# A change to a kernel

A Trainium2 kernel in raw Bass. Each change is traced through the code before it is run; then its result is given, and at the end why.

## The inputs

From the reference program:

~~~python
kernel_name = 'mk_adj_resnorm_d1_adj_512_c69fc3'
_drawn_inputs = setup_inputs
def setup_inputs(seed: int = 0):
    np.random.seed(seed)
    _w = jnp.asarray
    def _rec_inputs():
        import jax
        import jax.numpy as jnp
        _gk = jax.random.key(seed)
        x = -0.0002928 + 1 * jax.random.normal(jax.random.fold_in(_gk, 1), (8, 2048, 512), jnp.float32)
        _w = (1.0 + jnp.arange(2048, dtype=jnp.float32)) ** -0.5
        _w = _w / _w.mean()
        _pij = jnp.clip(0.00390625 * _w[:, None] * _w[None, :], 0.0, 1.0)
        _a = jax.random.uniform(jax.random.fold_in(_gk, 2), (8, 2048, 2048)) < _pij
        adj = _a.astype(jnp.int32)
        return x, adj
    x, adj = _rec_inputs()
    def _L0_gnn_setup():
        import jax, jax.numpy as jnp
        import numpy as np
        ALPHA = 0.2
        K_NUM = 16
        NEG_INF = -9000000000000000.0
        key = jax.random.key(seed)
        k1, k2, k3, k4 = jax.random.split(key, 4)
        B, N, F_in, F_out = (4, 2048, 512, 512)
        h = jax.random.normal(k1, (B, N, F_in), dtype=jnp.float32)
        adj = jax.random.randint(k2, (B, N, N), 0, 2, dtype=jnp.int32)
        def xavier(k, shape, gain=1.414):
            fan_in, fan_out = (shape[0], shape[1])
            bound = gain * np.sqrt(6.0 / (fan_in + fan_out))
            return jax.random.uniform(k, shape, jnp.float32, -bound, bound)
        W = xavier(k3, (F_in, F_out))
        a = xavier(k4, (2 * F_out, 1))
        return {'h': h, 'adj': adj, 'W': W, 'a': a}
    _L0_gnn_all = _L0_gnn_setup()
    _L0_gnn_in = {k: v for k, v in _L0_gnn_all.items() if k in ('W', 'a', )}
    del _L0_gnn_all
    return {
        "x": x,
        "adj": adj,
        "L0_gnn_W": _L0_gnn_in["W"],
        "L0_gnn_a": _L0_gnn_in["a"],
    }
def setup_inputs(seed=0):
    import zlib
    import numpy as np
    out = dict(_drawn_inputs(seed))
    spreads = {}
    factors = {}
    for name, (base, spread) in spreads.items():
        noise = np.random.default_rng([zlib.crc32(name.encode()), seed]).standard_normal(out[name].shape)
        drawn = base * np.exp(spread * noise) if base else spread * noise
        out[name] = jnp.asarray(drawn.astype(out[name].dtype))
    for name, factor in factors.items():
        out[name] = (out[name] * factor).astype(out[name].dtype)
    return out
~~~

## The kernel

This version passes the check below. Parts that the changes do not touch are left out, as marked.

~~~python
# ... lines 1 to 3 stand in the diff
P = 128
FP32 = mybir.dt.float32
FP16 = mybir.dt.float16
I32 = mybir.dt.int32
ALU = mybir.AluOpType
ACT = mybir.ActivationFunctionType
AX = mybir.AxisListType
LRELU_SLOPE = 0.2
LN_EPS = 1e-5
D_SCALE = 2.0 ** -60
# ... lines 14 to 29 stand in the diff
    T = N // P
    CT = 4
    FT = F // P
    HT = T // 2
    NTILE = B * T
    CW = CT * P
    assert FT == CT and N % CW == 0
    x_rows = x.rearrange("b n f -> (b n) f")
    adj_rows = adj.rearrange("b i j -> (b i) j")
    out_rows = out.rearrange("b n f -> (b n) f")
    x_feat = x.rearrange("b (t p) (k f) -> b k p t f", p=P, k=FT)
    w_tiles = w.rearrange("(t p) n -> p t n", p=P)
    a_rows = a.rearrange("(k n) u -> u k n", k=2)
    ctx = ExitStack()
    with ctx:
        def sb(name, shape, dt):
            return ctx.enter_context(nc.sbuf_tensor(name, shape, dt))
        def pb(name, shape, dt):
            return ctx.enter_context(nc.psum_tensor(name, shape, dt))
        def sem(name):
            return ctx.enter_context(nc.semaphore(name))
# ... lines 51 to 65 stand in the diff
        wa_row = sb("wa_row", [P, 2, F], FP32)
        d_row = sb("d_row", [P, N], FP32)
# ... lines 68 to 75 stand in the diff
        neg_s_next = sb("neg_s_next", [P, T], FP32)
        d_next = sb("d_next", [P, T], FP32)
        xmax_next = sb("xmax_next", [P, T], FP32)
# ... lines 79 to 85 stand in the diff
        exp_bias = sb("exp_bias", [P, 2, 2], FP32)
        neg_z = sb("neg_z", [P, 2], FP32)
        neg_m = sb("neg_m", [P, 2], FP32)
        thr_base = sb("thr_base", [P, 2], FP32)
        thr = sb("thr", [P, 2], FP32)
        z_sum = sb("z_sum", [P, 2], FP32)
        z_inv = sb("z_inv", [P, 2], FP32)
        h_scale = sb("h_scale", [P, T], FP32)
        stats = sb("stats", [P, 2, 6], FP32)
        mean_var = sb("mean_var", [P, 2, 2], FP32)
# ... lines 96 to 113 stand in the diff
        s_ready = sem("s_ready")
        x_exp_done, x_scale_ready = sem("x_exp_done"), sem("x_scale_ready")
        unscale_ready = sem("unscale_ready")
        v_ready, top8_ready, row_scale_ready = sem("v_ready"), sem("top8_ready"), sem("row_scale_ready")
        neg_z_ready, neg_m_ready = sem("neg_z_ready"), sem("neg_m_ready")
        rest_ready, top16_ready = sem("rest_ready"), sem("top16_ready")
        thr_base_ready, thr_ready = sem("thr_base_ready"), sem("thr_ready")
        bias_ready, e_joined, e_selected = sem("bias_ready"), sem("e_joined"), sem("e_selected")
        z_inv_ready, h_scale_ready = sem("z_inv_ready"), sem("h_scale_ready")
# ... lines 123 to 139 stand in the diff
        block = ctx.enter_context(nc.Block())
# ... lines 141 to 146 stand in the diff
            dot_tiles.append(list(range(at, at + n)))
# ... lines 148 to 154 stand in the diff
            with engine.Fori(1, B - 1) as b:
                for t in range(T):
                    step(b, t, lambda lag: True, True)
            for t in range(T):
                step(B - 1, t, lambda lag: True, False)
            for t in range(drain):
                step(B, t, lambda lag, t=t: t < lag, False)
        @block.sync
        def _(sp):
            def load_adj(g, slot):
                sp.dma_start(adj_t[:, slot, :], adj_rows[bass.ds(g * P, P), :]).then_inc(adj_in[slot], 16)
            def load_x_dot(b, t, n):
                if not isinstance(n, int) or n >= 2:
                    sp.wait_ge(x_dot_done, n - 1)
                sp.dma_start(x_dot[:, t % 2, :], x_rows[bass.ds((b * T + t) * P, P), :]).then_inc(x_dot_in[t % 2], 16)
            sp.dma_start(e_t[:, 0, :].rearrange("p (t n) -> p t n", t=FT), w_tiles).then_inc(w_in, 16)
            sp.dma_start(e_t[:, 1, 0:2 * F].rearrange("p (k n) -> p k n", k=2),
                         a_rows.to_broadcast([P, 2, F])).then_inc(a_in, 16)
            sp.wait_ge(w_dot_done, 2 * FT)
            with nc.allow_non_contiguous_dma(reason="1024 words once"):
                for k in range(2):
                    sp.dma_start(wa_scratch[k, :].rearrange("(t p) -> p t", p=P),
                                 wa_col[:, k, :]).then_inc(wa_out, 16)
            for t in range(2):
                load_x_dot(0, t, t)
                load_adj(t, t)
            sp.wait_ge(wa_out, 32)
            sp.dma_start(wa_row[:, :, :], wa_scratch.rearrange("(u k) n -> u k n", u=1)
                         .to_broadcast([P, 2, F])).then_inc(wa_in, 16)
            for t in range(2, T):
                load_x_dot(0, t, t)
            def exchange_d_out(b):
                sp.wait_ge(x_dot_done, (b + 1) * T)
                with nc.allow_non_contiguous_dma(reason="2048 words a batch"):
                    sp.dma_start(d_scratch[bass.ds(b, 1), :].rearrange("u (t p) -> p (u t)", p=P),
                                 d_next[:, :]).then_inc(d_out, 16)
            def exchange_d_in(b):
                sp.wait_ge(d_out, 16 * (b + 1))
                sp.dma_start(d_row[:, :], d_scratch[bass.ds(b, 1), :].to_broadcast([P, N])).then_inc(d_row_in, 16)
            exchange_d_out(0)
            exchange_d_in(0)
            def step(b, t, has, more):
                g = b * T + t
# ... lines 198 to 231 stand in the diff
        @block.vector
        def _(dve):
            def exponent_scale(exp_tile, max_ap, max_ready, max_count, exp_done, count, done):
                dve.wait_ge(max_ready, max_count)
                nc.vector.tensor_scalar(exp_tile[:, 0:1], max_ap.bitcast(I32), EXP_MASK, None,
                                        ALU.bitwise_and).then_inc(exp_done, 1)
                dve.wait_ge(exp_done, count + 1)
                nc.vector.tensor_scalar(exp_tile[:, 0:1], exp_tile[:, 0:1], float((TOP_EXP + 1) * EXP_ONE), None,
                                        ALU.max).then_inc(exp_done, 1)
                dve.wait_ge(exp_done, count + 2)
                nc.vector.tensor_scalar(exp_tile[:, 2:3], exp_tile[:, 0:1], float(-TOP_EXP * EXP_ONE), None,
                                        ALU.add).then_inc(exp_done, 1)
                nc.vector.tensor_scalar(exp_tile[:, 1:2], exp_tile[:, 0:1], -1.0,
                                        float((254 + TOP_EXP) * EXP_ONE), ALU.mult, ALU.add).then_inc(done, 1)
            w_f = e_t[:, 0, :].rearrange("p (t n) -> p t n", t=FT)
            a_f = e_t[:, 1, 0:2 * F].rearrange("p (k n) -> p k n", k=2)
            dve.wait_ge(w_in, 16)
            dve.wait_ge(a_in, 16)
            for k, factor in enumerate((-1.0, D_SCALE)):
# ... lines 251 to 257 stand in the diff
                                    apply_absolute_value=True).then_inc(w_max_done, 1)
            def dots(b, i):
                slot = i % 2
                dve.wait_ge(x_dot_in[slot], 16 * (b * (T // 2) + i // 2 + 1))
                nc.vector.tensor_reduce(xmax_next[:, i:i + 1], x_dot[:, slot, :], axis=AX.X, op=ALU.max,
# ... lines 263 to 272 stand in the diff
                dve.wait_ge(x_dot_done, (b + 1) * T)
                nc.vector.tensor_reduce(x_max[:, 0:1], xmax_next[:, :], axis=AX.X,
                                        op=ALU.max).then_inc(x_red_done, 1)
            exponent_scale(w_exp, w_max[:, 1:2], w_max_all, 1, w_exp_done, 0, w_exp_done)
            dve.wait_ge(w_hi_done, 1)
            nc.vector.scalar_tensor_tensor(out=w_lo[:, :, :].rearrange("p t n -> p (t n)"), in0=e_t[:, 0, :],
                                           scalar=w_exp[:, 1:2].bitcast(FP32),
                                           in1=w_hi[:, :, :].rearrange("p t n -> p (t n)"),
                                           op0=ALU.mult, op1=ALU.subtract).then_inc(w_lo_done, 1)
            dve.wait_ge(wa_in, 16)
            for i in range(T):
                dots(0, i)
            reduce_x_max(0)
            def step(b, t, has, more):
                g = b * T + t
                slot = t % 2
                last = (t - 1) % 2
                if has(0):
                    if t == 0:
                        dve.wait_ge(x_dot_done, (b + 1) * T)
# ... lines 293 to 300 stand in the diff
                    if has(2):
                        dve.wait_ge(e_selected, g - 1)
                    nc.vector.scalar_tensor_tensor(out=v_t[:, slot, :], in0=adj_t[:, slot, :], scalar=0.5,
                                                   in1=d_row[:, :], op0=ALU.subtract,
                                                   op1=ALU.min).then_inc(v_ready, 1)
                    wait_apart(dve, v_ready, g + 1)
                    nc.vector.max(top[:, slot, 0:8], v_t[:, slot, :]).then_inc(top8_ready, 1)
                    dve.wait_ge(top8_ready, g + 1)
                    nc.vector.tensor_scalar(row_scale[:, slot, 0:1], top[:, slot, 0:1], NO_NEIGHBOUR, -1.0 / D_SCALE,
                                            ALU.is_ge, ALU.mult)
                    nc.vector.tensor_scalar(row_scale[:, slot, 1:2], top[:, slot, 0:1], NO_NEIGHBOUR, 1.0 / D_SCALE,
                                            ALU.is_ge, ALU.mult)
                    nc.vector.tensor_scalar(row_scale[:, slot, 2:3], top[:, slot, 0:1], NO_NEIGHBOUR,
# ... lines 314 to 319 stand in the diff
                                                   in1=adj_t[:, last, :].bitcast(FP32), op0=ALU.mult, op1=ALU.max,
                                                   accum_out=z_sum[:, last:last + 1]).then_inc(e_joined, 1)
                if has(0) and more:
                    for i in dot_tiles[t][:1]:
                        dots(b + 1, i)
                if has(0):
                    dve.wait_ge(row_scale_ready, g + 1)
                    if t == 0:
                        dve.wait_ge(s_ready, b + 1)
                    nc.vector.scalar_tensor_tensor(out=neg_z[:, slot:slot + 1], in0=top[:, slot, 0:1],
                                                   scalar=row_scale[:, slot, 0:1], in1=neg_s[:, t:t + 1],
                                                   op0=ALU.mult, op1=ALU.add).then_inc(neg_z_ready, 1)
                if has(LAG_STATS) and (has(0) or t < LAG_STATS):
# ... lines 333 to 355 stand in the diff
                if has(0) and t == 1:
                    exponent_scale(x_exp, x_max[:, 1:2], x_max_all, b + 1, x_exp_done, 3 * b, x_scale_ready)
                if has(LAG_SELECT):
                    dve.wait_ge(e_joined, g)
                    dve.wait_ge(thr_ready, g)
                    nc.vector.reciprocal(z_inv[:, last:last + 1], z_sum[:, last:last + 1]).then_inc(z_inv_ready, 1)
                    nc.vector.scalar_tensor_tensor(out=e_t[:, last, :], in0=v_t[:, last, :],
                                                   scalar=thr[:, last:last + 1], in1=e_t[:, last, :],
                                                   op0=ALU.is_ge, op1=ALU.mult).then_inc(e_selected, 1)
# ... lines 365 to 371 stand in the diff
                    dve.wait_ge(z_inv_ready, g)
                    nc.vector.tensor_scalar(h_scale[:, (t - 1) % T:(t - 1) % T + 1], z_inv[:, last:last + 1],
                                            unscale[:, 0:1], None, ALU.mult).then_inc(h_scale_ready, 1)
                if has(0):
                    nc.vector.match_replace(out=adj_t[:, slot, :].bitcast(FP32), in_to_replace=top[:, slot, 0:8],
                                            in_values=v_t[:, slot, :], imm_value=FAR).then_inc(rest_ready, 1)
                    wait_apart(dve, rest_ready, g + 1)
                    nc.vector.max(top[:, slot, 8:16], adj_t[:, slot, :].bitcast(FP32)).then_inc(top16_ready, 1)
                    dve.wait_ge(top16_ready, g + 1)
                    nc.vector.scalar_tensor_tensor(out=thr[:, slot:slot + 1], in0=top[:, slot, 15:16],
                                                   scalar=NO_NEIGHBOUR, in1=thr_base[:, slot:slot + 1],
# ... lines 383 to 389 stand in the diff
            act.wait_ge(w_exp_done, 4)
            nc.scalar.activation(w_hi[:, :, :].rearrange("p t n -> p (t n)"), e_t[:, 0, :], ACT.Copy,
                                 scale=w_exp[:, 1:2].bitcast(FP32)).then_inc(w_hi_done, 1)
            def step(b, t, has, more):
                g = b * T + t
# ... lines 395 to 412 stand in the diff
                    act.wait_ge(y_done, q + 1)
                    if has(LAG_Y + 2):
                        act.wait_ge(y_lo_done, q - 1)
                    nc.scalar.activation(y_f[:, tq % 2, :], y_ps[tq % 2][:, :], ACT.Copy, scale=Y_SCALE)
                    if has(LAG_Y + 2 * CT) and tq % CT == 0:
                        act.wait_ge(h_done, q - CT)
                    nc.scalar.activation(y_hi[:, (tq // CT) % 2, tq % CT, :], y_ps[tq % 2][:, :], ACT.Copy,
                                         scale=Y_SCALE).then_inc(y_copied, 1)
                if has(LAG_ELU):
                    j = g - LAG_ELU
                    tj = t - LAG_ELU
                    act.wait_ge(h_done, j + 1)
# ... lines 425 to 431 stand in the diff
                if has(0) and X_SPLIT_AT <= t < X_SPLIT_AT + FT:
                    k = t - X_SPLIT_AT
                    if k == 0:
                        act.wait_ge(x_scale_ready, b + 1)
# ... lines 436 to 448 stand in the diff
                                         scale=row_scale[:, slot, 1:2])
                    act.wait_ge(top16_ready, g + 1)
                    nc.scalar.activation(adj_t[:, slot, :].bitcast(FP32), v_t[:, slot, :], ACT.Exp,
                                         bias=exp_bias[:, slot, 1:2],
                                         scale=row_scale[:, slot, 2:3]).then_inc(exps_ready, 1)
            walk(act, step, LAG_ELU)
        @block.gpsimd
        def _(pool):
            nc.gpsimd.memset(minus_half[:], -0.5)
            nc.gpsimd.memset(ident[:], 0.0).then_inc(consts_set, 1)
            pool.wait_ge(consts_set, 1)
            nc.gpsimd.affine_select(out=ident[:], in_=ident[:], compare_op=ALU.not_equal, fill=1.0, base=0,
                                    pattern=[[-1, P]], channel_multiplier=1).then_inc(ident_ready, 1)
            pool.wait_ge(w_max_done, 1)
            nc.gpsimd.partition_all_reduce(w_max[:, 1:2], w_max[:, 0:1], P, bass.bass_isa.ReduceOp.max) \
                .then_inc(w_max_all, 1)
            def all_max(b):
                wait_apart(pool, x_red_done, b + 1)
                if not (isinstance(b, int) and b == 0):
                    wait_apart(pool, x_exp_done, 3 * b)
                nc.gpsimd.partition_all_reduce(x_max[:, 1:2], x_max[:, 0:1], P, bass.bass_isa.ReduceOp.max) \
                    .then_inc(x_max_all, 1)
# ... lines 471 to 548 stand in the diff
                for c in range(T):
                    xh, xl = x_hi[:, c, k * P:(k + 1) * P], x_lo[:, c, k * P:(k + 1) * P]
                    eh, el = et_hi[:, chunk, c, :], et_lo[:, chunk, c, :]
                    acc = y_ps[tq % 2][:, :]
                    nc.tensor.matmul(acc, xh, eh, start=(c == 0), stop=False)
                    nc.tensor.matmul(acc, xh, el, start=False, stop=False)
                    last = nc.tensor.matmul(acc, xl, eh, start=False, stop=(c == T - 1))
                last.then_inc(y_done, 1)
            def h_tile(j, tj, first_two):
                k, chunk = tj % CT, (tj // CT) % 2
                if k == 0:
                    pe.wait_ge(y_lo_done, j + CT)
                if not first_two:
                    pe.wait_ge(elu_parts_ready, j - 1)
                for c in range(FT):
                    yh, yl = y_hi[:, chunk, c, k * P:(k + 1) * P], y_lo[:, chunk, c, k * P:(k + 1) * P]
                    acc = h_ps[tj % 2][:, :]
                    nc.tensor.matmul(acc, yh, w_hi[:, c, :], start=(c == 0), stop=False)
                    nc.tensor.matmul(acc, yh, w_lo[:, c, :], start=False, stop=False)
                    last = nc.tensor.matmul(acc, yl, w_hi[:, c, :], start=False, stop=(c == FT - 1))
                last.then_inc(h_done, 1)
# ... lines 570 to 582 stand in the diff
            eight(0, lo=1)
            with pe.Fori(1, NTILE // U - 1) as u:
                eight(u)
            eight(NTILE // U - 1, hi=1)
            for t in range(CT):
                h_tile(NTILE - CT + t, U - CT + t, False)
def kernel(**inputs):
    import numpy as np
    import concourse.bacc as bacc
    from concourse.bass_utils import run_bass_kernel_spmd
    nc = bacc.Bacc("TRN2", target_bir_lowering=False, num_devices=1, dynamic_dma_scratch_size=1024)
# ... lines 594 to 598 left out
    B, N, F = inputs["x"].shape
    args.append(nc.dram_tensor("out_0", (B, N, F), FP32, kind="ExternalOutput").ap())
    args.append(nc.dram_tensor("d_scratch", (B, N), FP32, kind="Internal").ap())
    args.append(nc.dram_tensor("wa_scratch", (2, F), FP32, kind="Internal").ap())
# ... lines 603 to 605 left out
~~~

## The check

Each version is built for the chip and then run in the instruction-level simulator with its race detector on. The run must end, and the outputs must be finite and agree with the reference within bounds. A version can fail by a data race, a semaphore race, a deadlock, NaN or inf, wrong values, a read of memory that it has not written, or a refusal by the build. The simulator fills memory that was never written with NaN and refuses most reads of bytes that still belong to an earlier tile.

## Change 1, to the kernel above

~~~diff
--- before.py
+++ after.py
@@ -1,3 +1,4 @@
+import math
 from contextlib import ExitStack
 import concourse.bass as bass
 from concourse import mybir
@@ -14,16 +15,16 @@
 NO_NEIGHBOUR = -0.25
 FAR = -1.0e30
 TOP_EXP = 14
-E_SCALE = 2.0 ** TOP_EXP
+E_LOG_SCALE = TOP_EXP * math.log(2.0)
 Y_SCALE = 2.0 ** -25
 EXP_MASK = 0x7F800000
 EXP_ONE = 1 << 23
 LAG_SELECT = 1
 LAG_SPLIT = 2
-LAG_Y = 7
-LAG_ELU = 11
-LAG_STATS = 12
-LAG_NORM = 13
+LAG_COPY = 3
+LAG_Y = 8
+LAG_ELU = 12
+LAG_STATS = 13
 LAG_STORE = 14
 def gat_kernel(nc, x, adj, w, a, out, d_scratch, wa_scratch):
     B, N, F = x.shape
@@ -51,15 +52,16 @@
         adj_t = sb("adj_t", [P, 2, N], I32)
         v_t = sb("v_t", [P, 2, N], FP32)
         e_t = sb("e_t", [P, 2, N], FP32)
-        et_f = sb("et_f", [P, 2, HT, P], FP32)
+        e_hi = sb("e_hi", [P, N], FP16)
+        e_lo = sb("e_lo", [P, N], FP16)
         et_hi = sb("et_hi", [P, 2, T, CW], FP16)
         et_lo = sb("et_lo", [P, 2, T, CW], FP16)
         x_hi = sb("x_hi", [P, T, F], FP16)
         x_lo = sb("x_lo", [P, T, F], FP16)
-        x_stage = sb("x_stage", [P, HT, P], FP32)
+        x_stage = sb("x_stage", [P, 2, HT, P], FP32)
         x_dot = sb("x_dot", [P, 2, F], FP32)
-        res_t = sb("res_t", [P, 4, F], FP32)
-        ex_t = sb("ex_t", [P, 2, F], FP32)
+        res_t = sb("res_t", [P, 2, F], FP32)
+        ex_t = sb("ex_t", [P, 4, F], FP32)
         rl_t = sb("rl_t", [P, 2, F], FP32)
         w_hi = sb("w_hi", [P, FT, F], FP16)
         w_lo = sb("w_lo", [P, FT, F], FP16)
@@ -68,8 +70,8 @@
         y_f = sb("y_f", [P, 2, CW], FP32)
         y_hi = sb("y_hi", [P, 2, FT, CW], FP16)
         y_lo = sb("y_lo", [P, 2, FT, CW], FP16)
-        dot_junk = sb("dot_junk", [P, 2, F], mybir.dt.bfloat16)
-        ident = sb("ident", [P, P], FP32)
+        dot_junk = sb("dot_junk", [P, F], mybir.dt.bfloat16)
+        ident = sb("ident", [P, P], FP16)
         wa_col = sb("wa_col", [P, 2, FT], FP32)
         w_max = sb("w_max", [P, 2], FP32)
         w_exp = sb("w_exp", [P, 3], I32)
@@ -79,7 +81,7 @@
         x_max = sb("x_max", [P, 2], FP32)
         x_exp = sb("x_exp", [P, 3], I32)
         neg_s = sb("neg_s", [P, T], FP32)
-        pos_s = sb("pos_s", [P, T], FP32)
+        s_off = sb("s_off", [P, 2, T], FP32)
         unscale = sb("unscale", [P, 1], FP32)
         top = sb("top", [P, 2, 16], FP32)
         row_scale = sb("row_scale", [P, 2, 3], FP32)
@@ -96,18 +98,20 @@
         var_eps = sb("var_eps", [P, 2], FP32)
         rstd = sb("rstd", [P, 2], FP32)
         minus_half = sb("minus_half", [P, 1], FP32)
-        tr_ps = pb("tr_ps", [P, T, P], FP32)
+        tr_ps = [pb(f"tr_ps{i}", [P, T, P], FP16) for i in range(2)]
         y_ps = [pb(f"y_ps{i}", [P, CW], FP32) for i in range(2)]
         h_ps = [pb(f"h_ps{i}", [P, F], FP32) for i in range(2)]
         adj_in = [sem(f"adj_in{i}") for i in range(2)]
         x_dot_in = [sem(f"x_dot_in{i}") for i in range(2)]
-        x_stage_in = sem("x_stage_in")
-        res_in = [sem(f"res_in{i}") for i in range(4)]
+        x_stage_in = [sem(f"x_stage_in{i}") for i in range(2)]
+        res_in = [sem(f"res_in{i}") for i in range(2)]
         stored = [sem(f"stored{i}") for i in range(4)]
         w_in, a_in = sem("w_in"), sem("a_in")
         wa_out, wa_in = sem("wa_out"), sem("wa_in")
         d_out, d_row_in = sem("d_out"), sem("d_row_in")
         w_dot_done = sem("w_dot_done")
+        x_lo_done = sem("x_lo_done")
+        exp_part_ready, normed = sem("exp_part_ready"), sem("normed")
         w_max_done, w_exp_done, w_lo_done = sem("w_max_done"), sem("w_exp_done"), sem("w_lo_done")
         x_dot_done = sem("x_dot_done")
         x_red_done = sem("x_red_done")
@@ -123,17 +127,16 @@
         stats_ready, mean_var_ready = sem("stats_ready"), sem("mean_var_ready")
         w_hi_done = sem("w_hi_done")
         exps_ready = sem("exps_ready")
+        e_hi_done = sem("e_hi_done")
         et_copied = sem("et_copied")
         y_copied = sem("y_copied")
         elu_parts_ready = sem("elu_parts_ready")
         x_hi_done = sem("x_hi_done")
         consts_set, ident_ready = sem("consts_set"), sem("ident_ready")
         w_max_all, x_max_all = sem("w_max_all"), sem("x_max_all")
-        et_lo_done = sem("et_lo_done")
-        y_lo_done = sem("y_lo_done")
-        x_scaled, x_lo_done = sem("x_scaled"), sem("x_lo_done")
-        exp_part_ready, elu_ready, u_ready = sem("exp_part_ready"), sem("elu_ready"), sem("u_ready")
-        var_eps_ready, rstd_ready, normed = sem("var_eps_ready"), sem("rstd_ready"), sem("normed")
+        e_lo_done, y_lo_done = sem("e_lo_done"), sem("y_lo_done")
+        res_added, u_ready = sem("res_added"), sem("u_ready")
+        var_eps_ready, rstd_ready = sem("var_eps_ready"), sem("rstd_ready")
         transposed = sem("transposed")
         y_done = sem("y_done")
         h_done = sem("h_done")
@@ -141,6 +144,8 @@
         def wait_apart(engine, semaphore, count):
             engine.wait_ge(semaphore, count)
             engine.nop(nofuse=True)
+        def stored_count(g, t, lag):
+            return 16 * ((g - lag - (t - lag) % 4) // 4 + 1)
         dot_tiles, at = [], 0
         for t in range(T):
             n = 0 if t >= 13 else (2 if t % 4 == 3 else 1)
@@ -148,7 +153,7 @@
             at += n
         assert at == T
         DOTS_DONE = 13
-        X_SPLIT_AT = 3
+        X_SPLIT_AT = 4
         def walk(engine, step, drain):
             for t in range(T):
                 step(0, t, lambda lag, t=t: t >= lag, True)
@@ -198,34 +203,33 @@
                 if has(0) and has(1) and (more or t < T - 1):
                     sp.wait_ge(e_joined, g)
                     load_adj(g + 1, (t + 1) % 2)
-                if has(LAG_ELU):
-                    j = g - LAG_ELU
-                    slot = (t - LAG_ELU) % 4
-                    if has(LAG_ELU + 4):
-                        sp.wait_ge(stored[slot], 16 * ((j - (t - LAG_ELU) % 4) // 4))
-                    sp.dma_start(res_t[:, slot, :], x_rows[bass.ds(j * P, P), :]).then_inc(res_in[slot], 16)
+                if has(0) and more:
+                    for i in dot_tiles[t]:
+                        load_x_dot(b + 1, i, (b + 1) * T + i)
+                    if t == DOTS_DONE:
+                        exchange_d_out(b + 1)
+                if has(LAG_ELU - 1):
+                    j = g - (LAG_ELU - 1)
+                    cj = t - (LAG_ELU - 1)
+                    if has(LAG_ELU + 1):
+                        sp.wait_ge(res_added, j - 1)
+                    sp.dma_start(res_t[:, cj % 2, :], x_rows[bass.ds(j * P, P), :]).then_inc(res_in[cj % 2], 16)
+                if has(0):
+                    k = t + 1 - X_SPLIT_AT
+                    if 0 <= k < FT:
+                        for h in range(2):
+                            if k or not isinstance(b, int) or b:
+                                sp.wait_ge(x_lo_done, (b * FT + k) * 2 - 1 + h)
+                            sp.dma_start(x_stage[:, h, :, :], x_feat[bass.ds(b, 1), k, :, h * HT:(h + 1) * HT, :]
+                                         .rearrange("u p t f -> (u p) t f")).then_inc(x_stage_in[h], 16)
+                if has(0) and more and t == T - 1:
+                    sp.wait_ge(v_ready, g + 1)
+                    exchange_d_in(b + 1)
                 if has(LAG_STORE):
                     j = g - LAG_STORE
                     slot = (t - LAG_STORE) % 4
                     sp.wait_ge(normed, j + 1)
-                    sp.dma_start(out_rows[bass.ds(j * P, P), :], res_t[:, slot, :]).then_inc(stored[slot], 16)
-                if not has(0):
-                    return
-                if more:
-                    for i in dot_tiles[t]:
-                        load_x_dot(b + 1, i, (b + 1) * T + i)
-                    if t == DOTS_DONE:
-                        exchange_d_out(b + 1)
-                if more and t == T - 1:
-                    sp.wait_ge(v_ready, g + 1)
-                    exchange_d_in(b + 1)
-                for h, k in ((1, t - X_SPLIT_AT), (0, t - X_SPLIT_AT + 1)):
-                    if 0 <= k < FT:
-                        n = (b * FT + k) * 2 + h
-                        if k or h or not isinstance(b, int) or b:
-                            sp.wait_ge(x_lo_done, n)
-                        sp.dma_start(x_stage[:, :, :], x_feat[bass.ds(b, 1), k, :, h * HT:(h + 1) * HT, :]
-                                     .rearrange("u p t f -> (u p) t f")).then_inc(x_stage_in, 16)
+                    sp.dma_start(out_rows[bass.ds(j * P, P), :], ex_t[:, slot, :]).then_inc(stored[slot], 16)
             walk(sp, step, LAG_STORE)
             for slot in range(4):
                 sp.wait_ge(stored[slot], 16 * (NTILE // 4))
@@ -251,7 +255,7 @@
                 for t in range(FT):
                     if k or t:
                         dve.wait_ge(w_dot_done, k * FT + t)
-                    nc.vector.scalar_tensor_tensor(out=dot_junk[:, 0, :], in0=w_f[:, t, :], scalar=factor,
+                    nc.vector.scalar_tensor_tensor(out=dot_junk[:, :], in0=w_f[:, t, :], scalar=factor,
                                                    in1=a_f[:, k, :], op0=ALU.mult, op1=ALU.mult,
                                                    accum_out=wa_col[:, k, t:t + 1]).then_inc(w_dot_done, 1)
             nc.vector.tensor_reduce(w_max[:, 0:1], e_t[:, 0, :], axis=AX.X, op=ALU.max,
@@ -263,10 +267,10 @@
                                         apply_absolute_value=True)
                 if i or not isinstance(b, int) or b:
                     dve.wait_ge(x_dot_done, b * T + i)
-                nc.vector.scalar_tensor_tensor(out=dot_junk[:, 0, :], in0=x_dot[:, slot, :], scalar=1.0,
+                nc.vector.scalar_tensor_tensor(out=dot_junk[:, :], in0=x_dot[:, slot, :], scalar=1.0,
                                                in1=wa_row[:, 0, :], op0=ALU.mult, op1=ALU.mult,
                                                accum_out=neg_s_next[:, i:i + 1])
-                nc.vector.scalar_tensor_tensor(out=dot_junk[:, 1, :], in0=x_dot[:, slot, :], scalar=1.0,
+                nc.vector.scalar_tensor_tensor(out=x_dot[:, slot, :], in0=x_dot[:, slot, :], scalar=1.0,
                                                in1=wa_row[:, 1, :], op0=ALU.mult, op1=ALU.mult,
                                                accum_out=d_next[:, i:i + 1]).then_inc(x_dot_done, 1)
             def reduce_x_max(b):
@@ -293,8 +297,10 @@
                         if has(1):
                             dve.wait_ge(exps_ready, g)
                         nc.vector.tensor_copy(neg_s[:, :], neg_s_next[:, :])
-                        nc.vector.tensor_scalar(pos_s[:, :], neg_s_next[:, :], -1.0, None,
-                                                ALU.mult).then_inc(s_ready, 1)
+                        nc.vector.tensor_scalar(s_off[:, 0, :], neg_s_next[:, :], -1.0, E_LOG_SCALE,
+                                                ALU.mult, ALU.add)
+                        nc.vector.tensor_scalar(s_off[:, 1, :], neg_s_next[:, :], -LRELU_SLOPE, E_LOG_SCALE,
+                                                ALU.mult, ALU.add).then_inc(s_ready, 1)
                     if t == 0:
                         dve.wait_ge(d_row_in, 16 * (b + 1))
                     dve.wait_ge(adj_in[slot], 16 * (b * (T // 2) + t // 2 + 1))
@@ -314,6 +320,12 @@
                                             LRELU_SLOPE / D_SCALE, ALU.is_ge, ALU.mult)
                     nc.vector.tensor_scalar(thr_base[:, slot:slot + 1], top[:, slot, 0:1], NO_NEIGHBOUR, FAR,
                                             ALU.is_lt, ALU.mult).then_inc(row_scale_ready, 1)
+                if has(LAG_STORE):
+                    i = g - LAG_STORE
+                    ni = t - LAG_STORE
+                    dve.wait_ge(rstd_ready, i + 1)
+                    nc.vector.tensor_scalar(ex_t[:, ni % 4, :], ex_t[:, ni % 4, :], mean_var[:, ni % 2, 0:1],
+                                            rstd[:, ni % 2:ni % 2 + 1], ALU.subtract, ALU.mult).then_inc(normed, 1)
                 if has(LAG_SELECT):
                     dve.wait_ge(exps_ready, g)
                     nc.vector.scalar_tensor_tensor(out=e_t[:, last, :], in0=e_t[:, last, :], scalar=1.0,
@@ -333,23 +345,20 @@
                     j = g - LAG_STATS
                     js = (t - LAG_STATS)
                     dve.wait_ge(u_ready, j + 1)
-                    nc.vector.bn_stats(stats[:, js % 2, :], res_t[:, js % 4, :]).then_inc(stats_ready, 1)
+                    nc.vector.bn_stats(stats[:, js % 2, :], ex_t[:, js % 4, :]).then_inc(stats_ready, 1)
                 if has(0):
                     dve.wait_ge(neg_z_ready, g + 1)
                     nc.vector.scalar_tensor_tensor(out=neg_m[:, slot:slot + 1], in0=neg_z[:, slot:slot + 1],
                                                    scalar=LRELU_SLOPE, in1=neg_z[:, slot:slot + 1],
                                                    op0=ALU.mult, op1=ALU.min).then_inc(neg_m_ready, 1)
                 if has(LAG_STATS):
-                    if has(LAG_STATS + 2):
-                        dve.wait_ge(normed, j - 1)
                     wait_apart(dve, stats_ready, j + 1)
                     nc.vector.bn_aggr(mean_var[:, js % 2, :], stats[:, js % 2, :]).then_inc(mean_var_ready, 1)
                 if has(0):
                     dve.wait_ge(neg_m_ready, g + 1)
-                    nc.vector.tensor_tensor(exp_bias[:, slot, 0:1], pos_s[:, t:t + 1], neg_m[:, slot:slot + 1], ALU.add)
-                    nc.vector.scalar_tensor_tensor(out=exp_bias[:, slot, 1:2], in0=pos_s[:, t:t + 1],
-                                                   scalar=LRELU_SLOPE, in1=neg_m[:, slot:slot + 1],
-                                                   op0=ALU.mult, op1=ALU.add).then_inc(bias_ready, 1)
+                    nc.vector.tensor_tensor(exp_bias[:, slot, 0:1], s_off[:, 0, t:t + 1], neg_m[:, slot:slot + 1], ALU.add)
+                    nc.vector.tensor_tensor(exp_bias[:, slot, 1:2], s_off[:, 1, t:t + 1], neg_m[:, slot:slot + 1],
+                                            ALU.add).then_inc(bias_ready, 1)
                 if has(0) and more:
                     for i in dot_tiles[t][1:]:
                         dots(b + 1, i)
@@ -365,7 +374,7 @@
                 if has(0) and t == 1:
                     dve.wait_ge(x_exp_done, 3 * b + 3)
                     nc.vector.tensor_scalar(unscale[:, :], x_exp[:, 2:3].bitcast(FP32),
-                                            w_exp[:, 2:3].bitcast(FP32), 1.0 / (E_SCALE * Y_SCALE),
+                                            w_exp[:, 2:3].bitcast(FP32), 1.0 / Y_SCALE,
                                             ALU.mult, ALU.mult).then_inc(unscale_ready, 1)
                     dve.wait_ge(unscale_ready, b + 1)
                 if has(LAG_SELECT):
@@ -383,7 +392,21 @@
                                                    op0=ALU.max, op1=ALU.add).then_inc(thr_ready, 1)
                 if has(0) and more and t == DOTS_DONE:
                     reduce_x_max(b + 1)
-            walk(dve, step, LAG_STATS)
+                if has(0) and 0 <= t - X_SPLIT_AT < FT:
+                    k = t - X_SPLIT_AT
+                    for h in range(2):
+                        dve.wait_ge(x_hi_done, (b * FT + k) * 2 + h + 1)
+                        nc.vector.scalar_tensor_tensor(out=x_lo[:, h * HT:(h + 1) * HT, k * P:(k + 1) * P],
+                                                       in0=x_stage[:, h, :, :], scalar=x_exp[:, 1:2].bitcast(FP32),
+                                                       in1=x_hi[:, h * HT:(h + 1) * HT, k * P:(k + 1) * P],
+                                                       op0=ALU.mult, op1=ALU.subtract).then_inc(x_lo_done, 1)
+                if has(LAG_ELU):
+                    i = g - LAG_ELU
+                    ni = (t - LAG_ELU) % 4
+                    dve.wait_ge(elu_parts_ready, i + 1)
+                    nc.vector.tensor_scalar(ex_t[:, ni, :], ex_t[:, ni, :], 1.0, -1.0, ALU.min,
+                                            ALU.add).then_inc(exp_part_ready, 1)
+            walk(dve, step, LAG_STORE)
         @block.scalar
         def _(act):
             act.wait_ge(w_in, 16)
@@ -395,18 +418,20 @@
                 slot = t % 2
                 if has(LAG_SPLIT):
                     f = g - LAG_SPLIT
-                    tf = t - LAG_SPLIT
-                    chunk, col = (tf // CT) % 2, (tf % CT) * P
-                    for h in range(2):
-                        act.wait_ge(transposed, 2 * f + h + 1)
-                        if has(LAG_SPLIT + 1):
-                            act.wait_ge(et_lo_done, 2 * f + h - 1)
-                        half = tr_ps[:, h * HT:(h + 1) * HT, :]
-                        nc.scalar.activation(et_f[:, h, :, :], half, ACT.Copy, scale=E_SCALE)
-                        if h == 0 and has(LAG_SPLIT + 2 * CT) and tf % CT == 0:
-                            act.wait_ge(y_done, f - CT)
-                        nc.scalar.activation(et_hi[:, chunk, h * HT:(h + 1) * HT, col:col + P], half,
-                                             ACT.Copy, scale=E_SCALE).then_inc(et_copied, 1)
+                    act.wait_ge(e_selected, f + 1)
+                    if has(LAG_SPLIT + 1):
+                        act.wait_ge(transposed, 2 * f - 1)
+                    nc.scalar.activation(e_hi[:, :], e_t[:, slot, :], ACT.Copy).then_inc(e_hi_done, 1)
+                if has(LAG_COPY):
+                    c = g - LAG_COPY
+                    tc = t - LAG_COPY
+                    chunk, col = (tc // CT) % 2, (tc % CT) * P
+                    for h, part in enumerate((et_hi, et_lo)):
+                        act.wait_ge(transposed, 2 * c + h + 1)
+                        if h == 0 and has(LAG_COPY + 2 * CT) and tc % CT == 0:
+                            act.wait_ge(y_done, c - CT)
+                        nc.scalar.activation(part[:, chunk, :, col:col + P], tr_ps[h][:, :, :],
+                                             ACT.Copy).then_inc(et_copied, 1)
                 if has(LAG_Y):
                     q = g - LAG_Y
                     tq = t - LAG_Y
@@ -425,7 +450,9 @@
                     act.wait_ge(h_scale_ready, j + 1)
                     if has(LAG_ELU + 2):
                         act.wait_ge(u_ready, j - 1)
-                    nc.scalar.activation(ex_t[:, tj % 2, :], h_ps[tj % 2][:, :], ACT.Exp,
+                    if has(LAG_ELU + 4):
+                        act.wait_ge(stored[tj % 4], stored_count(g, t, LAG_ELU + 4))
+                    nc.scalar.activation(ex_t[:, tj % 4, :], h_ps[tj % 2][:, :], ACT.Exp,
                                          scale=h_scale[:, tj % T:tj % T + 1])
                     nc.scalar.activation(rl_t[:, tj % 2, :], h_ps[tj % 2][:, :], ACT.Relu,
                                          scale=h_scale[:, tj % T:tj % T + 1]).then_inc(elu_parts_ready, 1)
@@ -436,13 +463,13 @@
                     if has(T):
                         act.wait_ge(y_done, (b - 1) * T + T - CT + k + 1)
                     for h in range(2):
-                        act.wait_ge(x_stage_in, 16 * ((b * FT + k) * 2 + h + 1))
-                        nc.scalar.activation(x_hi[:, h * HT:(h + 1) * HT, k * P:(k + 1) * P], x_stage[:, :, :],
+                        act.wait_ge(x_stage_in[h], 16 * (b * FT + k + 1))
+                        nc.scalar.activation(x_hi[:, h * HT:(h + 1) * HT, k * P:(k + 1) * P], x_stage[:, h, :, :],
                                              ACT.Copy, scale=x_exp[:, 1:2].bitcast(FP32)).then_inc(x_hi_done, 1)
                 if has(0):
                     act.wait_ge(bias_ready, g + 1)
                     if has(2):
-                        act.wait_ge(transposed, 2 * (g - 1))
+                        act.wait_ge(e_lo_done, g - 1)
                     else:
                         act.wait_ge(w_lo_done, 1)
                     nc.scalar.activation(e_t[:, slot, :], v_t[:, slot, :], ACT.Exp, bias=exp_bias[:, slot, 0:1],
@@ -471,78 +498,57 @@
             all_max(0)
             def step(b, t, has, more):
                 g = b * T + t
+                if has(LAG_STATS):
+                    j = g - LAG_STATS
+                    tj = t - LAG_STATS
+                    pool.wait_ge(exp_part_ready, j + 1)
+                    pool.wait_ge(res_added, j + 1)
+                    nc.gpsimd.tensor_tensor(ex_t[:, tj % 4, :], ex_t[:, tj % 4, :], rl_t[:, tj % 2, :],
+                                            ALU.add).then_inc(u_ready, 1)
                 if has(LAG_SPLIT):
                     f = g - LAG_SPLIT
-                    tf = t - LAG_SPLIT
-                    chunk, col = (tf // CT) % 2, (tf % CT) * P
-                    for h in range(2):
-                        pool.wait_ge(et_copied, 2 * f + h + 1)
-                        nc.gpsimd.tensor_tensor(et_lo[:, chunk, h * HT:(h + 1) * HT, col:col + P], et_f[:, h, :, :],
-                                                et_hi[:, chunk, h * HT:(h + 1) * HT, col:col + P],
-                                                ALU.subtract).then_inc(et_lo_done, 1)
+                    if has(LAG_SPLIT + 1):
+                        pool.wait_ge(transposed, 2 * f)
+                    pool.wait_ge(e_hi_done, f + 1)
+                    nc.gpsimd.tensor_tensor(e_lo[:, :], e_t[:, t % 2, :], e_hi[:, :],
+                                            ALU.subtract).then_inc(e_lo_done, 1)
                 if has(LAG_Y):
                     q = g - LAG_Y
                     tq = t - LAG_Y
                     pool.wait_ge(y_copied, q + 1)
                     nc.gpsimd.tensor_tensor(y_lo[:, (tq // CT) % 2, tq % CT, :], y_f[:, tq % 2, :],
                                             y_hi[:, (tq // CT) % 2, tq % CT, :], ALU.subtract).then_inc(y_lo_done, 1)
-                if has(LAG_NORM):
-                    j = g - LAG_NORM
-                    tj = t - LAG_NORM
+                if has(LAG_ELU):
+                    i = g - LAG_ELU
+                    ti = t - LAG_ELU
+                    pool.wait_ge(elu_parts_ready, i + 1)
+                    pool.wait_ge(res_in[ti % 2], 16 * ((b * T + t - LAG_ELU - ti % 2) // 2 + 1))
+                    nc.gpsimd.tensor_tensor(rl_t[:, ti % 2, :], res_t[:, ti % 2, :], rl_t[:, ti % 2, :],
+                                            ALU.add).then_inc(res_added, 1)
+                if has(LAG_STATS):
                     wait_apart(pool, mean_var_ready, j + 1)
                     nc.gpsimd.tensor_scalar(var_eps[:, tj % 2:tj % 2 + 1], mean_var[:, tj % 2, 1:2], LN_EPS, None,
                                             ALU.add).then_inc(var_eps_ready, 1)
-                if has(LAG_ELU):
-                    i = g - LAG_ELU
-                    ti = t - LAG_ELU
-                    wait_apart(pool, elu_parts_ready, i + 1)
-                    nc.gpsimd.tensor_scalar(ex_t[:, ti % 2, :], ex_t[:, ti % 2, :], 1.0, -1.0, ALU.min,
-                                            ALU.add).then_inc(exp_part_ready, 1)
-                if has(LAG_NORM):
                     pool.wait_ge(var_eps_ready, j + 1)
                     nc.gpsimd.tensor_tensor(rstd[:, tj % 2:tj % 2 + 1], var_eps[:, tj % 2:tj % 2 + 1],
                                             minus_half[:, :], ALU.pow).then_inc(rstd_ready, 1)
-                if has(LAG_ELU):
-                    pool.wait_ge(exp_part_ready, i + 1)
-                    nc.gpsimd.tensor_tensor(ex_t[:, ti % 2, :], ex_t[:, ti % 2, :], rl_t[:, ti % 2, :],
-                                            ALU.add).then_inc(elu_ready, 1)
-                if has(LAG_NORM):
-                    wait_apart(pool, rstd_ready, j + 1)
-                    nc.gpsimd.tensor_scalar(res_t[:, tj % 4, :], res_t[:, tj % 4, :], mean_var[:, tj % 2, 0:1],
-                                            rstd[:, tj % 2:tj % 2 + 1], ALU.subtract, ALU.mult).then_inc(normed, 1)
-                if has(LAG_ELU):
-                    pool.wait_ge(elu_ready, i + 1)
-                    pool.wait_ge(res_in[ti % 4], 16 * ((i - ti % 4) // 4 + 1))
-                    nc.gpsimd.tensor_tensor(res_t[:, ti % 4, :], res_t[:, ti % 4, :], ex_t[:, ti % 2, :],
-                                            ALU.add).then_inc(u_ready, 1)
-                if has(0) and X_SPLIT_AT <= t < X_SPLIT_AT + FT:
-                    k = t - X_SPLIT_AT
-                    for h in range(2):
-                        n = (b * FT + k) * 2 + h
-                        wait_apart(pool, x_hi_done, n + 1)
-                        nc.gpsimd.tensor_scalar(x_stage[:, :, :], x_stage[:, :, :], x_exp[:, 1:2].bitcast(FP32), None,
-                                                ALU.mult).then_inc(x_scaled, 1)
-                        pool.wait_ge(x_scaled, n + 1)
-                        nc.gpsimd.tensor_tensor(x_lo[:, h * HT:(h + 1) * HT, k * P:(k + 1) * P], x_stage[:, :, :],
-                                                x_hi[:, h * HT:(h + 1) * HT, k * P:(k + 1) * P],
-                                                ALU.subtract).then_inc(x_lo_done, 1)
                 if has(0) and more and t == DOTS_DONE + 1:
                     all_max(b + 1)
-            walk(pool, step, LAG_NORM)
+            walk(pool, step, LAG_STATS)
         @block.tensor
         def _(pe):
-            def transpose_tile(f, tf, first):
-                pe.wait_ge(e_selected, f + 1)
-                for h in range(2):
+            def transpose_tile(f, first):
+                for h, (part, ready) in enumerate(((e_hi, e_hi_done), (e_lo, e_lo_done))):
+                    pe.wait_ge(ready, f + 1)
                     if not first:
                         pe.wait_ge(et_copied, 2 * f + h - 1)
-                    for c in range(h * HT, (h + 1) * HT):
-                        last = nc.tensor.transpose(tr_ps[:, c, :], e_t[:, tf % 2, c * P:(c + 1) * P], ident[:, :])
+                    for c in range(T):
+                        last = nc.tensor.transpose(tr_ps[h][:, c, :], part[:, c * P:(c + 1) * P], ident[:, :])
                     last.then_inc(transposed, 1)
             def y_group(q, tq, b, first_two):
                 k, chunk = tq % CT, (tq // CT) % 2
                 if k == 0:
-                    pe.wait_ge(et_lo_done, 2 * (q + CT))
+                    pe.wait_ge(et_copied, 2 * (q + CT))
                 pe.wait_ge(x_lo_done, 2 * (b * FT + k + 1))
                 if not first_two:
                     pe.wait_ge(y_copied, q - 1)
@@ -570,13 +576,13 @@
             pe.wait_ge(ident_ready, 1)
             pe.wait_ge(w_lo_done, 1)
             for f in range(CT):
-                transpose_tile(f, f, f == 0)
+                transpose_tile(f, f == 0)
             U = 2 * CT
             def eight(u, lo=0, hi=0):
                 for t in range(U):
                     g = u * U + t
                     if not (hi and t >= U - CT):
-                        transpose_tile(g + CT, t, False)
+                        transpose_tile(g + CT, False)
                     y_group(g, t, g // T, bool(lo) and t < 2)
                     if not (lo and t < CT):
                         h_tile(g - CT, t - CT, bool(lo) and t - CT < 2)
~~~

### Trace

1. Hunks in order.
- Constants: `E_SCALE` gives way to `E_LOG_SCALE`; `LAG_COPY` is new; Y, ELU and STATS become 8, 12, 13.
- SBUF: `et_f` out, `e_hi`, `e_lo` [P,2048] FP16 in (single-buffered); `x_stage` two slots, `res_t` two, `ex_t` four, `dot_junk` one row, `ident` FP16, `s_off` for `pos_s`.
- PSUM: `tr_ps` becomes two FP16 tensors. Semaphores: `e_hi_done`, `e_lo_done`, `res_added` in.
- sync: res load at lag 11, x_stage per half, store from `ex_t`.
- vector: scratch in `x_dot`, `s_off`, normalisation, x_lo and min/add moved here.
- scalar: e_hi split, copies of both parts, `stored` wait.
- gpsimd: e_lo, residual add, u. tensor: transposes of e_hi and e_lo.

2. Space. In bytes per partition: adj, v, e_t 49152; e_hi/e_lo 8192; et 65536; x_hi/x_lo 32768; x_stage 8192; x_dot 4096; res 4096; ex 8192; rl 4096; w 8192; wa_row 4096; d_row 8192; y_f 4096; y_hi/y_lo 16384; dot_junk 1024; ident 256. That is 226560. The small tensors, each rounded up to 32 B, add about 1216, giving 227776. With 1024 of DMA scratch it is 228800, under 224 KiB = 229376. Tight, yet it fits on the printed sizes.

3. PSUM. `tr_ps[i]` is 16·128·2 = 4096 B, two banks; 2·2 + 2 + 2 = 8 banks. The Trainium skill's PSUM page says a 2-byte transpose writes aligned pairs correctly at unit step with even runs; 128 columns at 256 B offsets satisfy that. Can PE write a bank that ACT reads? Tile f, half h waits `et_copied, 2 * f + h - 1`: for h=0 that is tile f-1's first copy, for h=1 its second. ACT waits `transposed, 2 * c + h + 1`. Closed.

4. Scaling. Exponents now carry 14·ln2, so e peaks near 16384, inside FP16. `z_sum` carries the same factor, and `unscale` drops `E_SCALE`, so it cancels in h. `s_off[:, 1]` is 0.2·s plus the offset. Consistent.

5. x_stage. Slot h for k waits `x_lo_done` ≥ (4b+k)·2-1+h, exactly (k-1,h)'s completion. For b=0, k=0 there is no wait and no earlier user. x_hi chunk k waits y_done (b-1)·16+12+k+1, the last group using that chunk. x_lo follows x_hi_done. Closed.

6. x_dot. The second product writes x_dot in place and increments `x_dot_done`; the reload waits n-1, so tile n-2 is complete. First use of dot_junk follows w_dot_done through the SP wait. Closed.

7. Output path. ex_t tile j overwrites j-4: at b=1, t=0, `stored_count` gives 16·(0//4+1)=16, tile 0's store. res_t load j waits `res_added, j - 1`, tile j-2. rl_t waits `u_ready, j - 1`. Removing `normed` before `bn_aggr`: normalisation of j-2 precedes `bn_stats` of j on the same engine, and `bn_aggr` waits `stats_ready, j + 1`, which covers both; `rstd_ready` covers Pool's variance read. Closed.

8. Deadlock. At step G, ACT needs tile G-3 transposed; PE needs e_hi, e_lo and et_copied from step G-1, after y(G-8) and h(G-12), whose y_lo tile G-9 is from step G-1. DVE's `u_ready` for G-13 comes at the top of Pool step G and needs exp_part from DVE step G-1. No cycle.

9. et_hi/et_lo: tile c with c%4==0 waits y_done c-4, covering groups c-8..c-5. Since `et_copied` counts both parts, y_group's 2(q+4) covers tiles through q+3. Closed.

10. e_lo has one buffer: Pool waits `transposed, 2 * f`, both halves of f-1. Closed for PE's reads.

11. e_hi has one buffer and two readers: PE's transpose h=0 and Pool's `e_lo = e_t - e_hi`. ACT writes it after `act.wait_ge(e_selected, f + 1)` and `act.wait_ge(transposed, 2 * f - 1)`. The latter is tile f-1, h=0, which PE runs after `e_hi_done` alone; the `e_lo_done` wait comes only before h=1. What then orders Pool's read of e_hi for f-1?

12. Middle trip: ACT step G=20, f=18. At the end of step 19, under `has(0)`, ACT waited `e_lo_done, g - 1` = 18, so Pool's tile 17 is finished. At the first use, G=3, f=1: step 2 has `has(2)` and waited 1. Covered in steady state, by the exponent's wait.

13. Drain. NTILE = 128. Step 128 (t=0): f=126; step 127 waited `e_lo_done` 126, covering tile 125. Good. Step 129 (t=1): `has(2)` holds, f=127, overwriting e_hi of tile 126. Step 128 has `has(0)` false, so the wait `e_lo_done` 127 never ran.

14. Indirect paths for step 129 are searched next.
- `transposed` ≥ 253 is tile 126, h=0. Before it PE waited `e_hi_done` 127 and `et_copied` 251, after tile 125, y(121) and h(117). 117%4 = 1, so no y_lo wait; none names e_lo of 126.
- `e_selected` ≥ 128 is DVE step 128. DVE there waits `rstd_ready` 115 (Pool step 127) and `u_ready` 116, which Pool raises at the top of step 128, before its e_lo of tile 126.
- ACT step 128 waits y_lo_done 119, u_ready 115 and a store of tile 112: all older Pool work. Its h_done 117 is PE's h(116), whose y_lo wait of 120 is Pool step 127.
None implies `e_lo_done` 127.

15. Hence ACT's write of e_hi for tile 127 and Pool's read of e_hi for tile 126 have no ordering. The architecture page of the Trainium skill says engines run in parallel and synchronise only through semaphores. Pool step 128 may still be reading its 2048 columns.

16. e_t in the drain: no new exponent overwrites it, so that wait's loss harms only e_hi. The PE read of e_hi for 126 is closed by 253.

17. Weighing: space, PSUM, scaling, ring counts and progress close. One unordered write-after-read remains, on e_hi in the last split, absent of any wait on every schedule. The forecast is a data race flagged near the end of the run.

Verdict before the run: it fails with a data race (chance of passing: 10 in 100).

### Result

The version failed with a data race.

~~~text
RaceCondition: Single-core race (core 0)
WRITE(e_hi) without proper synchronization with prior op READ(e_hi) which is Pool instruction #742, but this WRITE is only synchronized with Pool instructions through #741.
Prior Instruction I-5686 :  PL TensorTensor wait:S[e_hi_done]>=127 out=[dt.float16@e_lo_set:[[2048, 128], [1, 2048]]] in=[dt.float32@e_t_set:[[4096, 128], [1, 2048]], dt.float16@e_hi_set:[[2048, 128], [1, 2048]]] op=AluOpType.subtract  update:S[e_lo_done]++1
Current Instruction I-4802 : ACT Activation wait:S[transposed]>=253 out=[dt.float16@e_hi_set:[[2048, 128], [1, 2048]]] in=[dt.float32@e_t_set+2048:[[4096, 128], [1, 2048]], 0, 1, 0] func=ActivationFunctionType.Copy  update:S[e_hi_done]++1
~~~

## Trying a fix

Steps 13 to 15 found it. I-4802, ACT's e_hi split of tile 127 behind transposed>=253, overwrites what I-5686, Pool's subtract of tile 126 behind e_hi_done>=127, reads. Pool order reaches only #741, not #742; the split itself needs e_lo_done at f.

~~~diff
--- before.py
+++ after.py
@@ -422,4 +422,5 @@
                     if has(LAG_SPLIT + 1):
                         act.wait_ge(transposed, 2 * f - 1)
+                        act.wait_ge(e_lo_done, f)
                     nc.scalar.activation(e_hi[:, :], e_t[:, slot, :], ACT.Copy).then_inc(e_hi_done, 1)
                 if has(LAG_COPY):
~~~

For f = 127 the new wait asks for e_lo_done 127, the completion of Pool's subtract on tile 126; the transposed wait still guards PE's read. Up to step 128 the same count was already awaited before the previous exponent. For that count Pool's step 128 needs only exp_part_ready and res_added 116, transposed 252 and e_hi_done 127, all from before ACT's step 129, so no cycle appears. No space is added. The main risk is a second fault hidden by the first. Chance of passing: 87 in 100.

The patched version passed the check.

The run confirms that the single wait closes the reported pair and that the kernel then ends with right values in the simulator; the patched version was not run on a chip. It cures the fault and keeps the whole change. It gives up only the overlap of the last split with Pool's subtract of the tile before, which was itself the fault; earlier splits already had that order.

## Why change 1 failed

A single buffer may be written again only after every engine that reads it has finished, on each step where the write runs. This follows from the code and from the skill's statement that engines synchronise only through semaphores. In the older kernel `act.wait_ge(et_lo_done, 2 * f + h - 1)` guarded Pool's operand in the drain too. A chip could overwrite `e_hi` under Pool's read and spoil `e_lo` (not run).

The trace in hindsight. The forecast was right and reached the real cause. Steps 13 and 14 decided it, and their numbers recount correctly; the message's count of synchronized Pool instructions agrees with the `u_ready` path of step 14.

Step 11 is false in "which PE runs after `e_hi_done` alone": PE also waits `et_copied`, at 251 for tile 126, as step 14 states. That wait does not cover Pool's read.

The result settles the missing order, and the patched version's pass in the simulator bears out the progress argument of step 8 and the space sum of step 2 there. No step rested on left-out lines.

To carry over. When a single buffer has readers on more than one engine, check that each later write is ordered after all of their reads, by a wait of its own or through other waits, and check it in the drain as well, where waits under `has(0)` no longer run.
